# A change to a kernel

A Trainium2 kernel in raw Bass. Each change is traced through the code before it is run; then its result is given, and at the end why.

## The inputs

From the reference program:

~~~python
kernel_name = 'mk_adj_preln_d1_adj_128_6d1711'
_drawn_inputs = setup_inputs
def setup_inputs(seed: int = 0):
    np.random.seed(seed)
    _w = jnp.asarray
    def _rec_inputs():
        import jax
        import jax.numpy as jnp
        _gk = jax.random.key(seed)
        x = -9.806e-05 + 1 * jax.random.normal(jax.random.fold_in(_gk, 1), (8192, 128), jnp.float32)
        _w = (1.0 + jnp.arange(8192, dtype=jnp.float32)) ** -0.5
        _w = _w / _w.mean()
        _pij = jnp.clip(0.000488281 * _w[:, None] * _w[None, :], 0.0, 1.0)
        _a = jax.random.uniform(jax.random.fold_in(_gk, 2), (8192, 8192)) < _pij
        _a = jnp.logical_or(_a, jnp.eye(8192, dtype=bool))
        _af = _a.astype(jnp.float32)
        _af = _af * jax.random.uniform(jax.random.fold_in(_gk, 3), (8192, 8192), jnp.float32, 0.05, 1)
        adj = _af
        return x, adj
    x, adj = _rec_inputs()
    def _L0_gnn_setup():
        import jax, jax.numpy as jnp
        import numpy as np
        def _lap_mul(A, x):
            d = 1.0 / jnp.sqrt(jnp.sum(A, axis=-1))
            return d[:, None] * (A @ (d[:, None] * x))
        key = jax.random.key(seed)
        k1, k2, k3, k4, k5, k6 = jax.random.split(key, 6)
        N, D_IN, D_OUT = (4096, 128, 128)
        x = jax.random.normal(k1, (N, D_IN), dtype=jnp.float32)
        A = jax.random.uniform(k2, (N, N), dtype=jnp.float32)
        s1 = 1.0 / np.sqrt(D_IN)
        W1 = jax.random.uniform(k3, (D_IN, D_OUT), minval=-s1, maxval=s1, dtype=jnp.float32)
        b1 = jax.random.uniform(k4, (D_OUT,), minval=-s1, maxval=s1, dtype=jnp.float32)
        W2 = jax.random.uniform(k5, (D_IN, D_OUT), minval=-s1, maxval=s1, dtype=jnp.float32)
        b2 = jax.random.uniform(k6, (D_OUT,), minval=-s1, maxval=s1, dtype=jnp.float32)
        return {'x': x, 'A': A, 'W1': W1, 'b1': b1, 'W2': W2, 'b2': b2, 'sigma': 1, 'k': 4}
    _L0_gnn_all = _L0_gnn_setup()
    _L0_gnn_in = {k: v for k, v in _L0_gnn_all.items() if k in ('W1', 'b1', 'W2', 'b2', )}
    del _L0_gnn_all
    return {
        "x": x,
        "adj": adj,
        "L0_gnn_W1": _L0_gnn_in["W1"],
        "L0_gnn_b1": _L0_gnn_in["b1"],
        "L0_gnn_W2": _L0_gnn_in["W2"],
        "L0_gnn_b2": _L0_gnn_in["b2"],
    }
def setup_inputs(seed=0):
    import zlib
    import numpy as np
    out = dict(_drawn_inputs(seed))
    spreads = {}
    factors = {}
    for name, (base, spread) in spreads.items():
        noise = np.random.default_rng([zlib.crc32(name.encode()), seed]).standard_normal(out[name].shape)
        drawn = base * np.exp(spread * noise) if base else spread * noise
        out[name] = jnp.asarray(drawn.astype(out[name].dtype))
    for name, factor in factors.items():
        out[name] = (out[name] * factor).astype(out[name].dtype)
    return out
~~~

## The kernel

This version passes the check below. Parts that the changes do not touch are left out, as marked.

~~~python
from contextlib import ExitStack
import concourse.bass as bass
import concourse.mybir as mybir
import numpy as np
P = 128
N = 8192
D = 128
TILES = N // P
SLAB = 512
SLABS = N // SLAB
QT = SLAB // P
QUADS = TILES // QT
GROUPS = 8
SPG = SLABS // GROUPS
QPG = QUADS // GROUPS
PREPS = 4
# ... lines 17 to 19 left out
PARTS = 4
PART_QUADS = QUADS // PARTS
PART_TILES = TILES // PARTS
RING = 4
BLOCK = QT * SLAB
HALVES = 2
HALF = BLOCK // HALVES
# ... lines 27 to 38 stand in the diff
    AX = mybir.AxisListType
    ds = bass.ds
    x_tiles = x.rearrange("(t p) d -> p t d", p=P)
    out_tiles = out.rearrange("(t p) d -> p t d", p=P)
    hw2_tiles = hw2_table.rearrange("(t p) d -> p t d", p=P)
    w_tiles = w_table.rearrange("(t p) d -> p t d", p=P)
# ... lines 45 to 51 left out
    def mults_through(g, pos):
        return sum(mult for _, mult in order1(g)[:pos + 1])
    def mults_before(g):
        return sum(SPG * known(i) for i in range(g))
    MULTS1 = mults_before(GROUPS)
    READS1 = SLABS * QUADS
# ... lines 58 to 64 stand in the diff
    ADD_CREDIT = RING
    MULT_CREDIT = RING
    HALF_CREDIT = HALVES * RING
    TURN = 1
    ctx = ExitStack()
    with ctx:
        def sb(name, shape, dt=f32):
            return ctx.enter_context(nc.sbuf_tensor(name, shape, dt))
        def sem(name):
            return ctx.enter_context(nc.semaphore(name))
        place = [-(-nc.sbuf_base // 32) * 32]
        def room(nbytes):
            place[0] += nbytes
            return place[0] - nbytes
        def at(offset, name, shape, dt=f32):
            return nc.alloc_sbuf_tensor_at(name, shape, dt, offset=offset)
        def sb(name, shape, dt=f32):
            size = int(np.prod(shape[1:])) * {f32: 4, f32r: 4, u32: 4, bf16: 2}[dt]
            return at(room(-(-size // 32) * 32), name, shape, dt)
        r1 = room(4 * (N + PADT * P))
        xu = at(r1, "xu", [P, N])
        z_hi = at(r1, "z_hi", [P, N + PADT * P], f32r)
        w_hi = at(r1, "w_hi", [P, TILES, D], f32r)
# ... lines 88 to 95 left out
        z_lo = at(r2, "z_lo", [P, N + PADT * P], f32r)
        w_lo = at(r2, "w_lo", [P, TILES, D], f32r)
# ... lines 98 to 101 left out
        w_all = at(r3, "w_all", [P, TILES, D])
        r4 = room(4 * N)
        y_hi = at(r4, "y_hi", [P, TILES, D], f32r)
        row1 = at(r4, "row1", [P, N])
        gat = at(r4, "gat", [P, QT * TOPK * D])
        near = at(r4 + 8192, "near", [P, QT * D])
        oT = at(r4 + 10240, "oT", [P, SLAB])
# ... lines 109 to 119 stand in the diff
        d_row = at(r6 + 2048, "d_row", [P, SLAB])
        u_sum = at(r6 + 4096, "u_sum", [P, SLAB])
        z_slab = at(r6 + 6144, "z_slab", [P, SLAB])
        zsq = at(r6 + 8192, "zsq", [P, SLAB])
        rest = at(r6 + 10240, "rest", [P, SLAB])
        z2_hi = at(r6, "z2_hi", [P, 2, P], f32r)
        z2_lo = at(r6 + 1024, "z2_lo", [P, 2, P], f32r)
        v_all = at(r6 + 2048, "v_all", [P, PADT + TILES, TOPK])
        i_all = at(r6 + 3584, "i_all", [P, PADT + TILES, TOPK], u32)
        kern = at(r6 + 5120, "kern", [P, TILES, TOPK])
        gather_i = at(r6 + 6144, "gather_i", [P, QT * TOPK], u32)
        top_v = [at(r6 + 6272 + 32 * u, f"top_v{u}", [P, 8]) for u in range(2)]
        top_i = [at(r6 + 6336 + 32 * u, f"top_i{u}", [P, 8], u32) for u in range(2)]
        sq_mid = sb("sq_mid", [P, SLAB], bf16)
        ident = sb("ident", [P, P])
        ones = sb("ones", [P, P])
        neg_ones = sb("neg_ones", [P, P])
        part_rows = sb("part_rows", [P, P], bf16)
# ... lines 138 to 142 left out
        eps_dist = sb("eps_dist", [P, 1])
# ... lines 144 to 146 left out
        rowsum = sb("rowsum", [P, TILES])
        root = sb("root", [P, TILES])
        newton = sb("newton", [P, TILES])
        inverse = sb("inverse", [P, TILES])
        deg = sb("deg", [P, TILES])
        deg2 = sb("deg2", [P, TILES])
        near_sum = sb("near_sum", [P, TILES])
        nsq_col = sb("nsq_col", [P, TILES])
        sq_col = sb("sq_col", [P, TILES])
        assert place[0] <= nc.sbuf_usable_end
        xn = xu[:, :].rearrange("p (t d) -> p t d", d=D)
        psum = ctx.enter_context(nc.psum_tensor("psum", [P, 8 * SLAB], f32))
        def bank(i, n=1):
            return psum[:, i * SLAB:(i + n) * SLAB]
# ... lines 161 to 168 left out
        hi_made = sem("hi_made")
        lo_made = sem("lo_made")
        halves = sem("halves")
# ... lines 172 to 185 left out
        hw2_stored = sem("hw2_stored")
        hw2_loaded = sem("hw2_loaded")
        folded = sem("folded")
        rowsum_ps = sem("rowsum_ps")
        rowsum_saved = sem("rowsum_saved")
# ... lines 191 to 212 left out
        z2_made = sem("z2_made")
        score_ps = sem("score_ps")
        score_saved = sem("score_saved")
        clamped = sem("clamped")
        negated = sem("negated")
        max_found = sem("max_found")
        row_free = sem("row_free")
        top_saved = sem("top_saved")
        dist_made = sem("dist_made")
        kern_made = sem("kern_made")
        sum2_made = sem("sum2_made")
        root2_made = sem("root2_made")
        w_made = sem("w_made")
        w_hi_made = sem("w_hi_made")
        w_lo_made = sem("w_lo_made")
        w_stored = sem("w_stored")
        gather_i_made = sem("gather_i_made")
# ... lines 230 to 235 stand in the diff
        mix_step = sem("mix_step")
        outs_made = sem("outs_made")
        out_stored = sem("out_stored")
        waits_passed = sem("waits_passed")
        def wait_alone(eng, signal, value):
# ... lines 241 to 256 stand in the diff
            sp.dma_start(xn[:, 0:PREP_TILES, :], x_tiles[:, 0:PREP_TILES, :]).then_inc(x_loaded, 16)
            sp.dma_start(w12[:, 0, :], w1).then_inc(small_loaded, 16)
            sp.dma_start(w12[:, 1, :], w2).then_inc(small_loaded, 16)
            sp.dma_start(b1c[:, :], b1.rearrange("(p a) -> p a", a=1)).then_inc(small_loaded, 16)
            sp.wait_ge(row0_clear, 1)
            sp.dma_start(b2row[0:1, :], b2.rearrange("(a d) -> a d", a=1)).then_inc(small_loaded, 16)
            def load(slab, q, slot):
                sp.dma_start(ring[:, slot, :], at_blocks[slab, q, :, :]).then_inc(block_loaded[slot], 16)
# ... lines 265 to 280 left out
            def slot_free(this):
                wait_alone(sp, halves, this[0] * HALVES + (HALF_CREDIT - HALVES * (RING - 1)))
            sp.wait_ge(added, ADD_CREDIT + SLABS * ADDS)
            for k, (slab, q) in enumerate(blocks2):
                if k < RING:
                    sp.wait_ge(multiplied, MULT_CREDIT + MULTS1 - known(GROUPS - 1)
                               + mults_through(GROUPS - 1, k + QUADS - RING))
                else:
                    sp.wait_ge(halves, (k - RING + 1) * HALVES + HALF_CREDIT)
# ... lines 290 to 323 stand in the diff
                        store_out(slab - 2)
# ... lines 325 to 330 stand in the diff
            load_x(SLABS - 1)
            sp.wait_ge(outs_made, SLABS)
            store_out(SLABS - 1)
            sp.wait_ge(w_stored, 16 * PARTS)
            sp.wait_ge(out_stored, 16 * SLABS)
        @block.gpsimd
        def _(pool):
# ... lines 338 to 363 left out
            pool.wait_ge(z_made, SLABS)
            pool.wait_ge(sq_lo_made, SLABS)
            for u in range(2):
                nc.gpsimd.memset(top_v[u][:, :], 0.0).then_inc(tops_clear, 1)
                nc.gpsimd.memset(top_i[u][:, :], 0).then_inc(tops_clear, 1)
                for z2, z in ((z2_hi, z_hi), (z2_lo, z_lo)):
# ... lines 370 to 395 stand in the diff
                    pool.wait_ge(gathered, slab * (16 * GATHERS))
                    wait_alone(pool, near_made, slab * QT)
                nc.gpsimd.tensor_copy(gather_i[:, :],
                                      i_all[:, ds(slab * QT + PADT, QT), :].rearrange("p a k -> p (a k)")
                                      ).then_inc(gather_i_made, 1)
                wait_alone(pool, gather_i_made, slab + 1)
                for c in range(GATHERS):
                    nc.gpsimd.indirect_dma_start(
                        gat[:, c * D:(c + 1) * D], None, w_table[:, :],
                        bass.IndirectOffsetOnAxis(ap=gather_i[:, c:c + 1], axis=0)).then_inc(gathered, 16)
            gathers(0, True)
            with pool.Fori(1, SLABS) as slab:
                gathers(slab, False)
# ... lines 409 to 414 stand in the diff
            def root_of(slab):
                act.wait_ge(rowsum_ps, slab + (1 + TURN))
                nc.scalar.activation(root[:, 0:QT], row_ps[:, ds(slab * QT, QT)], ACT.Sqrt).then_inc(root_made, 1)
            def y_high(slab):
                wait_alone(act, y_made, slab + 1)
                nc.scalar.activation(y_hi[:, ds(slab * QT, QT), :], hw1[:, ds(slab * QT, QT), :],
                                     ACT.Copy).then_inc(y_hi_made, 1)
            def normalise(part):
                wait_alone(act, centred, part + 1)
# ... lines 424 to 426 left out
                nc.scalar.activation(std[:, :], var[:, :], ACT.Sqrt, bias=eps_ln[:, 0:1],
                                     scale=1.0 / D).then_inc(std_made, 1)
# ... lines 429 to 466 left out
            def high_parts(this):
                arrived(act, this)
                for hf in range(HALVES):
                    act.wait_ge(halves, this[0] * HALVES + (hf + HALF_CREDIT - HIGHS + 1))
                    nc.scalar.activation(a_hi[:, (HALVES * this[2] + hf) % HIGHS, :],
                                         ring[:, this[2], hf * HALF:(hf + 1) * HALF],
                                         ACT.Copy).then_inc(hi_made, 1)
# ... lines 474 to 487 left out
            for k in range(READS2 + 4):
# ... lines 489 to 496 left out
                if k - 1 in start2:
# ... lines 498 to 500 left out
                    if slab < SLABS:
                        if slab:
                            act.wait_ge(z_scaled, slab)
                        act.wait_ge(d_row_ps, slab + (1 + TURN))
# ... lines 505 to 546 stand in the diff
                    if pos == PART_QUADS + 1:
                        act.wait_ge(oT_ps, slab)
            last_pass(1, 1)
            with act.Fori(1, SLABS // 2) as pair:
# ... lines 551 to 554 left out
        def _(dve):
# ... lines 556 to 559 left out
            def step(ins):
                steps[0] += 1
                ins.then_inc(dve_step, 1)
                dve.wait_ge(dve_step, steps[0])
            def inverse_root(dst, src, rt, nt):
                step(nc.vector.reciprocal(dst, rt))
                step(nc.vector.tensor_tensor(nt, dst, dst, ALU.mult))
                step(nc.vector.tensor_tensor(nt, nt, src, ALU.mult))
                step(nc.vector.tensor_scalar(nt, nt, -0.5, 1.5, ALU.mult, ALU.add))
                step(nc.vector.tensor_tensor(dst, dst, nt, ALU.mult))
# ... lines 570 to 586 left out
            for g in range(GROUPS):
                prep = g * SPG < PREP_SLABS
                def sweep1(slab, first=False):
# ... lines 590 to 619 left out
                    nc.vector.tensor_tensor(half[:, :], acc[:, 0:BLOCK // 2], acc[:, BLOCK // 2:BLOCK],
                                            ALU.add).then_inc(folded, 1)
                    dve.wait_ge(folded, slab * 2 + (1 + TURN))
                    dve.wait_ge(rowsum_ps, slab + TURN)
                    nc.vector.tensor_tensor(colsum[:, :], half[:, 0:SLAB], half[:, SLAB:2 * SLAB],
                                            ALU.add).then_inc(folded, 1)
                if g == 0:
                    sweep1(0, True)
                with dve.Fori(max(SPG * g, 1), SPG * (g + 1)) as slab:
                    sweep1(slab)
# ... lines 630 to 636 stand in the diff
            def split_squares(slab):
                if slab:
                    dve.wait_ge(sq_lo_made, slab)
                dve.wait_ge(sq_hi_made, slab + 1)
                nc.vector.tensor_tensor(rest[:, :], bank(5), nsq[:, ds(slab * SLAB, SLAB)],
                                        ALU.subtract).then_inc(sq_rest, 1)
                dve.wait_ge(sq_mid_made, slab + 1)
                dve.wait_ge(sq_rest, slab + (1 + TURN))
                nc.vector.tensor_tensor(nsq[64:96, ds(slab * SLAB, SLAB)], rest[64:96, :], sq_mid[64:96, :],
                                        ALU.subtract).then_inc(sq_lo_made, 1)
# ... lines 647 to 671 left out
            for k in range(READS2 + 4):
# ... lines 673 to 679 left out
                if k == 2:
                    degrees(SLABS - 1)
                    nc.vector.tensor_copy(rowsum[:, :], row_ps).then_inc(rowsum_saved, 1)
# ... lines 683 to 685 left out
                    z_of(start2.index(k) - 1)
                if k - 1 in start2[1:]:
                    z_low(start2.index(k - 1) - 1)
# ... lines 689 to 714 stand in the diff
                rows_c = gat[:, c * TOPK * D:(c + 1) * TOPK * D]
                g3 = rows_c.rearrange("p (k d) -> p k d", d=D)
                weights = kern[:, ds(slab * QT + c, 1), :].rearrange("p t k -> p (t k)")
                nc.vector.tensor_tensor(g3, g3, weights.unsqueeze(2).to_broadcast([P, TOPK, D]),
                                        ALU.mult).then_inc(near_step, 1)
                wait_alone(dve, near_step, slab * QT + (c + 1))
                nc.vector.tensor_reduce(near[:, c * D:(c + 1) * D], rows_c.rearrange("p (k d) -> p d k", d=D),
                                        AX.X, ALU.add).then_inc(near_made, 1)
            def output(slab, stage):
                m3 = mix[:, :].rearrange("p (c d) -> p c d", d=D)
                if stage == 0:
                    dve.wait_ge(near_made, slab * QT + QT)
                    dve.wait_ge(oT_ps, slab + 1)
                    nc.vector.tensor_tensor(mix[:, :], bank(4), near[:, :], ALU.add).then_inc(mix_step, 1)
# ... lines 729 to 732 left out
                elif stage == 2:
                    dve.wait_ge(mix_step, slab * 3 + 2)
                    nc.vector.tensor_tensor(m3, m3, b2all[:, :].unsqueeze(1).to_broadcast([P, QT, D]),
                                            ALU.add).then_inc(mix_step, 1)
                else:
# ... lines 738 to 756 stand in the diff
                    if QUADS // 2 <= pos < QUADS // 2 + 4:
                        output(slab - 1, pos - QUADS // 2)
            last_pass(1)
            with dve.Fori(1, SLABS // 2) as pair:
# ... lines 761 to 767 left out
        def _(pe):
# ... lines 769 to 776 left out
            def prepare(b):
                pe.wait_ge(h_made, b + 1)
                for c in range(QT):
                    ins = nc.tensor.transpose(bank(4)[:, c * P:(c + 1) * P], hs[:, c, :], ident[:, :])
# ... lines 781 to 786 left out
            def product(dst, q, slot, first, last):
                for c in range(QT):
                    ins = nc.tensor.matmul(dst, hw1[:, q * QT + c, :], ring[:, slot, c * SLAB:(c + 1) * SLAB],
                                           start=first and c == 0, stop=last and c == QT - 1)
                ins.then_inc(multiplied, 1)
            for g in range(GROUPS):
                if g > 2:
                    pe.wait_ge(partial_saved, SPG * (g - 2))
                with pe.Fori(SPG * g, SPG * (g + 1)) as slab:
# ... lines 796 to 798 left out
                    dst = psum[:, ds((slab - SPG * g + SPG * (g % 2)) * SLAB, SLAB)]
# ... lines 800 to 804 left out
                    pe.wait_ge(folded, slab * 2 + (2 + TURN))
                    for c in range(QT):
                        ins = nc.tensor.matmul(row_ps[:, ds(slab * QT + c, 1)], colsum[:, c * P:(c + 1) * P],
                                               ones[:, 0:1], start=True, stop=True)
# ... lines 809 to 815 stand in the diff
                        cols = a_hi[:, (HALVES * this[2] + hf) % HIGHS, c * SLAB:(c + 1) * SLAB]
                        nc.tensor.matmul(dst, v_hi[:, t, :], cols, start=first and hf == 0 and c == 0, stop=False)
                        nc.tensor.matmul(dst, v_lo[:, t, :], cols, start=False, stop=False)
                    pe.wait_ge(lo_made, turn)
                    for c in range(QT // HALVES):
                        t = q * QT + hf * (QT // HALVES) + c
                        i = hf * HALF + c * SLAB
                        ins = nc.tensor.matmul(dst, v_hi[:, t, :], ring_lo[:, this[2], i:i + SLAB], start=False,
                                               stop=last and hf == HALVES - 1 and c == QT // HALVES - 1)
                    ins.then_inc(halves, 1)
            def squares(slab):
# ... lines 827 to 829 left out
                for c in range(QT):
                    ins = nc.tensor.matmul(bank(6)[:, c:c + 1], zsq[:, c * P:(c + 1) * P], neg_ones[:, 0:1],
# ... lines 832 to 834 left out
            for k in range(READS2 + 2):
                if k < READS2:
# ... lines 837 to 842 left out
                    split_product(bank(slab % 4), y_hi, y_lo, q, split2(k), first, last)
                    if first:
                        pe.wait_ge(diag_made, slab + 1)
                        pe.wait_ge(d_row_made, slab + TURN)
# ... lines 847 to 884 stand in the diff
                    last_pass(pair * 2 + odd, odd)
            transposes(SLABS - 1)
def kernel(x, adj, L0_gnn_W1, L0_gnn_b1, L0_gnn_W2, L0_gnn_b2):
    import concourse.bacc as bacc
    from concourse.bass_utils import run_bass_kernel_spmd
    at = np.asarray(adj).T.reshape(QUADS, QT, P, SLABS, SLAB)
    at = np.ascontiguousarray(at.transpose(3, 0, 2, 1, 4)).reshape(SLABS, QUADS, P, BLOCK)
    arrays = {
        "x": np.ascontiguousarray(x), "at_blocks": at,
        "w1": np.ascontiguousarray(L0_gnn_W1), "b1": np.ascontiguousarray(L0_gnn_b1),
        "w2": np.ascontiguousarray(L0_gnn_W2), "b2": np.ascontiguousarray(L0_gnn_b2),
    }
    nc = bacc.Bacc("TRN2", target_bir_lowering=False, num_devices=1, dynamic_dma_scratch_size=8192)
    f32 = mybir.dt.float32
# ... lines 899 to 905 stand in the diff
~~~

## The check

Each version is built for the chip and then run in the instruction-level simulator with its race detector on. The run must end, and the outputs must be finite and agree with the reference within bounds. A version can fail by a data race, a semaphore race, a deadlock, NaN or inf, wrong values, a read of memory that it has not written, or a refusal by the build. The simulator fills memory that was never written with NaN and refuses most reads of bytes that still belong to an earlier tile.

## Change 1, to the kernel above

~~~diff
--- before.py
+++ after.py
@@ -27,12 +27,18 @@
 HIGHS = 4
 TOPK = 4
 PADT = 2
-QUARTER = 2048
-QUARTERS = N // QUARTER
+CHUNKS = (((4, False, True), (3, True, False), (4, False, True), (3, True, False), (2, False, False)),
+          ((3, True, True), (4, False, True), (3, True, False), (4, False, False), (2, True, False)))
+NCHUNKS = len(CHUNKS[0])
+CLAMPS = 2
+assert all(sum(c[0] for c in cs) == SLABS and sum(c[2] for c in cs) == CLAMPS for cs in CHUNKS)
+EARLY = PART_TILES + 4
+EARLY_SLABS = (TILES - EARLY) // QT
+LAST_QUADS = QUADS - PART_QUADS
 EPS_LN = 1e-5
 EPS_DIST = 1e-10
 SLOPE = 0.1
-def build(nc, x, at_blocks, w1, b1, w2, b2, out, w_table, hw2_table):
+def build(nc, x, at_blocks, w1, b1, w2, b2, out, w_table, hw2_table, partials):
     f32, f32r, bf16, u32 = mybir.dt.float32, mybir.dt.float32r, mybir.dt.bfloat16, mybir.dt.uint32
     ALU = mybir.AluOpType
     ACT = mybir.ActivationFunctionType
@@ -58,7 +64,8 @@
     blocks2 = [(slab, q) for slab in range(SLABS) for q in range(known(slab // SPG), QUADS)]
     start2 = [[b[0] for b in blocks2].index(slab) for slab in range(SLABS)] + [len(blocks2)]
     READS2 = len(blocks2)
-    assert READS1 % RING == 0 and READS2 % RING == 0
+    READS3 = SLABS * PART_QUADS
+    assert READS1 % RING == 0 and READS2 % RING == 0 and PART_QUADS == RING == QT
     ADDS = QUADS - 1
     GATHERS = QT * TOPK
     CONSTANTS = 12
@@ -109,11 +116,15 @@
         xs = at(r4 + 12288, "xs", [P, QT * D])
         mix = at(r4 + 14336, "mix", [P, QT * D])
         outs = at(r4 + 16384, "outs", [P, QT * D])
+        part_in = at(r4 + 18432, "part_in", [P, SLAB])
         rows = [row0, row1]
         r5 = room(4 * RING * BLOCK)
         ring = at(r5, "ring", [P, RING, BLOCK])
         ring_lo = at(r5, "ring_lo", [P, RING, BLOCK], f32r)
-        a_hi = sb("a_hi", [P, HIGHS, HALF], f32r)
+        ra = room(4 * HIGHS * HALF)
+        a_hi = at(ra, "a_hi", [P, HIGHS, HALF], f32r)
+        w_first = at(ra, "w_first", [P, PART_TILES, D])
+        part_out = at(ra + 8192, "part_out", [P, SLAB])
         nsq = sb("nsq", [P, N], bf16)
         r6 = room(6 * 4 * SLAB)
         diag = at(r6, "diag", [P, SLAB])
@@ -230,6 +241,9 @@
         gathered = sem("gathered")
         near_step = sem("near_step")
         near_made = sem("near_made")
+        part_saved = sem("part_saved")
+        part_stored = sem("part_stored")
+        part_loaded = sem("part_loaded")
         oT_made = sem("oT_made")
         oT_ps = sem("oT_ps")
         xs_loaded = sem("xs_loaded")
@@ -241,16 +255,29 @@
             eng.wait_ge(signal, value)
             eng.sem_inc(waits_passed, 1)
         def split2(k):
-            return k, 16 * ((READS1 + k) // RING + 1), k % RING
+            return k, 16 * ((READS1 + k) // RING + 1), k % RING, k
+        def early(slab, pos):
+            return (slab * PART_QUADS + (READS2 + pos),
+                    slab * (16 * PART_QUADS // RING) + 16 * ((READS1 + READS2 + pos) // RING + 1), pos % RING)
         def split3(slab, pos):
-            return (slab * QUADS + (READS2 + pos),
-                    slab * (16 * QUADS // RING) + 16 * ((READS1 + READS2 + pos) // RING + 1), pos % RING)
+            return (slab * LAST_QUADS + (READS2 + READS3 + pos),
+                    slab * (16 * LAST_QUADS // RING) + 16 * ((READS1 + READS2 + READS3 + pos) // RING + 1),
+                    pos % RING, slab * LAST_QUADS + (READS2 + pos))
         def arrived(eng, this):
             eng.wait_ge(block_loaded[this[2]], this[1])
         def arrived1(eng, slab, pos):
             eng.wait_ge(block_loaded[pos % RING], slab * (16 * QUADS // RING) + 16 * (pos // RING + 1))
         def products_done(eng, count):
             eng.wait_ge(halves, count * HALVES + HALF_CREDIT)
+        def each_tile(eng, tile):
+            with eng.Fori(0, PART_TILES // 2 + 1) as pair:
+                for u in range(2):
+                    tile(lambda k, c=0, u=u: pair * (2 * k) + (u * k + c), u)
+            for t in range(PART_TILES + 2, EARLY):
+                tile(lambda k, c=0, t=t: t * k + c, t % 2, single=t)
+            with eng.Fori(0, EARLY_SLABS) as slab:
+                for q in range(QT):
+                    tile(lambda k, c=0, q=q: slab * (QT * k) + ((EARLY + q) * k + c), q % 2, slab=slab, q=q)
         block = ctx.enter_context(nc.Block())
         @block.sync
         def _(sp):
@@ -290,34 +317,49 @@
                 load(slab, q, k % RING)
             def reload(slab, pos):
                 slot_free(split3(slab, pos))
-                load(slab, pos, pos % RING)
-            for pos in range(RING):
-                slot_free(split3(0, pos))
-                load(0, pos, pos)
-            sp.wait_ge(hw2_stored, 16 * PREPS)
-            sp.wait_ge(row_free, 2 + TILES - 1)
-            sp.dma_start(w_all[:, :, :], hw2_tiles).then_inc(hw2_loaded, 16)
+                load(slab, PART_QUADS + pos, pos % RING)
+            def load_early(slab):
+                for pos in range(PART_QUADS):
+                    slot_free(early(slab, pos))
+                    load(slab, pos, pos)
             def store_w(part):
                 sp.wait_ge(w_made, part + 1)
                 t = slice(part * PART_TILES, (part + 1) * PART_TILES)
-                sp.dma_start(w_tiles[:, t, :], w_all[:, t, :]).then_inc(w_stored, 16)
+                sp.dma_start(w_tiles[:, t, :], w_all[:, t, :] if part else w_first[:, :, :]).then_inc(w_stored, 16)
             def load_x(slab):
                 sp.dma_start(xs[:, :].rearrange("p (c d) -> p c d", d=D),
                              x_tiles[:, ds(slab * QT, QT), :]).then_inc(xs_loaded, 16)
             def store_out(slab):
                 sp.dma_start(out_tiles[:, ds(slab * QT, QT), :],
                              outs[:, :].rearrange("p (c d) -> p c d", d=D)).then_inc(out_stored, 16)
+            def load_part(slab):
+                sp.dma_start(part_in[:, :], partials[:, ds(slab * SLAB, SLAB)]).then_inc(part_loaded, 16)
+            load_early(0)
+            sp.wait_ge(hw2_stored, 16 * PREPS)
+            sp.dma_start(w_first[:, :, :], hw2_tiles[:, 0:PART_TILES, :]).then_inc(hw2_loaded, 16)
             store_w(0)
+            with sp.Fori(1, EARLY_SLABS + 2) as slab:
+                load_early(slab)
+            sp.wait_ge(row_free, 2 + TILES - 1)
+            sp.dma_start(w_all[:, PART_TILES:, :], hw2_tiles[:, PART_TILES:, :]).then_inc(hw2_loaded, 16)
+            with sp.Fori(EARLY_SLABS + 2, SLABS - 1) as slab:
+                load_early(slab)
             for part in range(1, PARTS):
                 store_w(part)
-                for pos in range(PART_QUADS * part, PART_QUADS * (part + 1)):
-                    reload(0, pos)
-            for pos in range(QUADS):
+            load_early(SLABS - 1)
+            for pos in range(LAST_QUADS):
+                reload(0, pos)
+            sp.wait_ge(part_stored, 16 * (SLABS + TURN))
+            load_part(0)
+            for pos in range(LAST_QUADS):
                 reload(1, pos)
-                if pos == QUADS // 4:
+                if pos == PART_QUADS:
                     load_x(0)
+                if pos == PART_QUADS + 3:
+                    sp.wait_ge(oT_ps, 1)
+                    load_part(1)
             with sp.Fori(2, SLABS) as slab:
-                for pos in range(QUADS):
+                for pos in range(LAST_QUADS):
                     reload(slab, pos)
                     if pos == PART_QUADS:
                         wait_alone(sp, outs_made, slab - 1)
@@ -325,6 +367,9 @@
                     if pos == PART_QUADS + 2:
                         wait_alone(sp, out_stored, (slab - 1) * 16)
                         load_x(slab - 1)
+                    if pos == PART_QUADS + 3:
+                        wait_alone(sp, oT_ps, slab)
+                        load_part(slab)
             sp.wait_ge(outs_made, SLABS - 1)
             store_out(SLABS - 2)
             sp.wait_ge(out_stored, 16 * (SLABS - 1))
@@ -370,26 +415,28 @@
                     zt = z[:, u * P:(u + 1) * P].bitcast(f32)
                     nc.gpsimd.tensor_tensor(z2[:, u, :], zt, zt, ALU.add).then_inc(z2_made, 1)
             pool.wait_ge(tops_clear, 4)
-            with pool.Fori(0, TILES // 2) as pair:
-                for u in range(2):
-                    wait_alone(pool, row_free, pair * 2 + (u + 1))
-                    nc.gpsimd.tensor_copy(v_all[:, ds(pair * 2 + u, 1), :].rearrange("p a k -> p (a k)"),
-                                          top_v[u][:, 0:TOPK])
-                    nc.gpsimd.tensor_copy(i_all[:, ds(pair * 2 + u, 1), :].rearrange("p a k -> p (a k)"),
-                                          top_i[u][:, 0:TOPK])
-                    for q in range(0, QUARTERS, 2):
-                        wait_alone(pool, score_saved, pair * (2 * QUARTERS) + (u * QUARTERS + q + 1 + 2))
-                        part = rows[u][:, q * QUARTER:(q + 1) * QUARTER]
+            def tile(at_tile, u, slab=None, q=None, single=None):
+                wait_alone(pool, row_free, at_tile(1, 1))
+                for kept, found in ((v_all, top_v), (i_all, top_i)):
+                    nc.gpsimd.tensor_copy(kept[:, ds(at_tile(1), 1), :].rearrange("p a k -> p (a k)"),
+                                          found[u][:, 0:TOPK]).then_inc(top_saved, 1)
+                start = 0
+                for i, (size, _, mine) in enumerate(CHUNKS[u]):
+                    if mine:
+                        wait_alone(pool, score_saved, at_tile(NCHUNKS, i + 1 + 2))
+                        part = rows[u][:, start * SLAB:(start + size) * SLAB]
                         nc.gpsimd.tensor_scalar(part, part, 0.0, None, ALU.min).then_inc(clamped, 1)
-                    wait_alone(pool, score_ps, pair * (2 * QUARTERS) + (u + 1) * QUARTERS)
-                    for z2, z in ((z2_hi, z_hi), (z2_lo, z_lo)):
-                        zt = z[:, ds(pair * (2 * P) + (u + 2) * P, P)].bitcast(f32)
-                        nc.gpsimd.tensor_tensor(z2[:, u, :], zt, zt, ALU.add).then_inc(z2_made, 1)
-            pool.wait_ge(row_free, TILES + 2)
+                    start += size
+                wait_alone(pool, score_ps, at_tile(NCHUNKS, NCHUNKS))
+                for z2, z in ((z2_hi, z_hi), (z2_lo, z_lo)):
+                    zt = z[:, ds(at_tile(P, 2 * P), P)].bitcast(f32)
+                    nc.gpsimd.tensor_tensor(z2[:, u, :], zt, zt, ALU.add).then_inc(z2_made, 1)
+            each_tile(pool, tile)
             for u in range(2):
+                pool.wait_ge(row_free, TILES + 1 + u)
                 nc.gpsimd.tensor_copy(v_all[:, TILES + u, :], top_v[u][:, 0:TOPK]).then_inc(top_saved, 1)
                 nc.gpsimd.tensor_copy(i_all[:, TILES + u, :], top_i[u][:, 0:TOPK]).then_inc(top_saved, 1)
-            pool.wait_ge(top_saved, 4)
+            pool.wait_ge(top_saved, 2 * (PADT + TILES))
             pool.wait_ge(w_stored, 16 * PARTS)
             def gathers(slab, first):
                 if not first:
@@ -409,6 +456,8 @@
         @block.scalar
         def _(act):
             act.sem_inc(d_row_made, TURN)
+            act.sem_inc(part_saved, TURN)
+            act.sem_inc(part_stored, 16 * TURN)
             act.wait_ge(const_made, CONSTANTS)
             act.wait_ge(b2_ps, 1)
             nc.scalar.activation(b2all[:, :], bank(4)[:, 0:D], ACT.Copy).then_inc(b2_made, 1)
@@ -505,42 +554,66 @@
                         nc.scalar.activation(d_row[:, :], bank(4), ACT.Copy).then_inc(d_row_made, 1)
             act.wait_ge(sq_lo_made, SLABS)
             act.sem_inc(score_saved, 2)
-            with act.Fori(0, TILES // 2) as pair:
-                for u in range(2):
-                    def negate(q):
-                        act.wait_ge(score_saved, pair * (2 * QUARTERS) + (u * QUARTERS + q + 1 + 2))
-                        part = rows[u][:, q * QUARTER:(q + 1) * QUARTER]
-                        nc.scalar.activation(part, part, ACT.Copy, scale=-1.0).then_inc(negated, 1)
-                    act.wait_ge(row_free, pair * 2 + (u + 1))
-                    for q in range(QUARTERS):
-                        wait_alone(act, score_ps, pair * (2 * QUARTERS) + (u * QUARTERS + q + 1))
-                        odd = q % 2
-                        nc.scalar.activation(rows[u][:, q * QUARTER:(q + 1) * QUARTER], bank(4 * odd, 4),
-                                             ACT.Relu if odd else ACT.Identity, scale=-1.0 if odd else 1.0,
-                                             bias=(sq_col if odd else nsq_col)[:, ds(pair * 2 + u, 1)]
-                                             ).then_inc(score_saved, 1)
-                        if q == 2:
-                            negate(1)
-                    negate(3)
-            act.wait_ge(top_saved, 4)
-            kv = kern[:, :, :].rearrange("p t k -> p (t k)")
-            nc.scalar.activation(kv, v_all[:, PADT:, :].rearrange("p t k -> p (t k)"), ACT.Sqrt,
-                                 bias=eps_dist[:, 0:1], scale=-1.0).then_inc(dist_made, 1)
-            act.wait_ge(dist_made, 1)
-            nc.scalar.activation(kv, kv, ACT.Exp, scale=-0.5).then_inc(kern_made, 1)
-            act.wait_ge(sum2_made, 1)
-            nc.scalar.activation(root[:, :], rowsum[:, :], ACT.Sqrt).then_inc(root2_made, 1)
-            for part in range(PARTS):
+            def similarities(t):
+                kv = kern[:, t, :].rearrange("p t k -> p (t k)")
+                nc.scalar.activation(kv, v_all[:, PADT + t.start:PADT + t.stop, :].rearrange("p t k -> p (t k)"),
+                                     ACT.Sqrt, bias=eps_dist[:, 0:1], scale=-1.0).then_inc(dist_made, 1)
+                act.wait_ge(dist_made, 1 + (t.start > 0))
+                nc.scalar.activation(kv, kv, ACT.Exp, scale=-0.5).then_inc(kern_made, 1)
+            def roots(t):
+                act.wait_ge(sum2_made, 1 + (t.start > 0))
+                nc.scalar.activation(root[:, t], rowsum[:, t], ACT.Sqrt).then_inc(root2_made, 1)
+            def save_part(slab, ps):
+                wait_alone(act, halves, slab * (PART_QUADS * HALVES)
+                           + ((READS2 + PART_QUADS) * HALVES + HALF_CREDIT))
+                wait_alone(act, part_stored, slab * 16 + 16 * TURN)
+                nc.scalar.activation(part_out[:, :], ps, ACT.Copy).then_inc(part_saved, 1)
+                wait_alone(act, part_saved, slab + (1 + TURN))
+                act.dma_start(partials[:, ds(slab * SLAB, SLAB)], part_out[:, :]).then_inc(part_stored, 16)
+            def tile(at_tile, u, slab=None, q=None, single=None):
+                def negate(i):
+                    act.wait_ge(score_saved, at_tile(NCHUNKS, i + 1 + 2))
+                    start = sum(c[0] for c in CHUNKS[u][:i])
+                    part = rows[u][:, start * SLAB:(start + CHUNKS[u][i][0]) * SLAB]
+                    nc.scalar.activation(part, part, ACT.Copy, scale=-1.0).then_inc(negated, 1)
+                if single == PART_TILES + 2:
+                    act.wait_ge(top_saved, 2 * (PADT + PART_TILES))
+                    similarities(slice(0, PART_TILES))
+                if single == PART_TILES + 3:
+                    roots(slice(0, PART_TILES))
+                act.wait_ge(row_free, at_tile(1, 1))
+                start = 0
+                for i, (size, upper, pools) in enumerate(CHUNKS[u]):
+                    wait_alone(act, score_ps, at_tile(NCHUNKS, i + 1))
+                    nc.scalar.activation(rows[u][:, start * SLAB:(start + size) * SLAB], bank(4 * upper, size),
+                                         ACT.Identity if pools else ACT.Relu, scale=1.0 if pools else -1.0,
+                                         bias=(nsq_col if pools else sq_col)[:, ds(at_tile(1), 1)]
+                                         ).then_inc(score_saved, 1)
+                    if i and not CHUNKS[u][i - 1][2]:
+                        negate(i - 1)
+                    start += size
+                negate(NCHUNKS - 1)
+                if q == QT - 1:
+                    save_part(slab, bank(7))
+            each_tile(act, tile)
+            act.wait_ge(top_saved, 2 * (PADT + TILES))
+            similarities(slice(PART_TILES, TILES))
+            roots(slice(PART_TILES, TILES))
+            for part in range(1, PARTS):
                 t = slice(part * PART_TILES, (part + 1) * PART_TILES)
                 act.wait_ge(w_made, part + 1)
                 nc.scalar.activation(w_hi[:, t, :], w_all[:, t, :], ACT.Copy).then_inc(w_hi_made, 1)
-                for pos in range(PART_QUADS * part, PART_QUADS * (part + 1)):
-                    high_parts(split3(0, pos))
+            with act.Fori(EARLY_SLABS, SLABS) as slab:
+                save_part(slab, psum[:, ds((slab - EARLY_SLABS + 3) * SLAB, SLAB)])
+            act.wait_ge(part_stored, 16 * (SLABS + TURN))
+            act.wait_ge(w_stored, 16)
+            for pos in range(LAST_QUADS):
+                high_parts(split3(0, pos))
             def out_to_sbuf(slab, odd):
-                products_done(act, slab * QUADS + (READS2 + QUADS))
+                products_done(act, slab * LAST_QUADS + (READS2 + READS3 + LAST_QUADS))
                 nc.scalar.activation(oT[:, :], bank(odd), ACT.Copy).then_inc(oT_made, 1)
             def last_pass(slab, odd):
-                for pos in range(QUADS):
+                for pos in range(LAST_QUADS):
                     high_parts(split3(slab, pos))
                     if pos == 1:
                         out_to_sbuf(slab - 1, 1 - odd)
@@ -630,7 +703,7 @@
             def low_parts(this):
                 for hf in range(HALVES):
                     here = slice(hf * HALF, (hf + 1) * HALF)
-                    dve.wait_ge(hi_made, this[0] * HALVES + (hf + 1))
+                    dve.wait_ge(hi_made, this[3] * HALVES + (hf + 1))
                     nc.vector.tensor_tensor(ring_lo[:, this[2], here], ring[:, this[2], here],
                                             a_hi[:, (HALVES * this[2] + hf) % HIGHS, :].bitcast(f32),
                                             ALU.subtract).then_inc(lo_made, 1)
@@ -689,26 +762,46 @@
             dve.wait_ge(sq_lo_made, SLABS)
             dve.wait_ge(tops_clear, 4)
             dve.sem_inc(row_free, 2)
-            with dve.Fori(0, TILES // 2) as pair:
-                for u in range(2):
-                    dve.wait_ge(negated, pair * QUARTERS + (u + 1) * (QUARTERS // 2))
-                    wait_alone(dve, clamped, pair * QUARTERS + (u + 1) * (QUARTERS // 2))
-                    nc.vector.max(top_v[u][:, :], rows[u][:, :]).then_inc(max_found, 1)
-                    wait_alone(dve, max_found, pair * 2 + (u + 1))
-                    nc.vector.max_index(top_i[u][:, :], top_v[u][:, :], rows[u][:, :]).then_inc(row_free, 1)
-            dve.wait_ge(kern_made, 1)
-            dve.wait_ge(rowsum_saved, 1)
-            step(nc.vector.tensor_reduce(near_sum[:, :], kern[:, :, :], AX.X, ALU.add))
-            nc.vector.tensor_tensor(rowsum[:, :], rowsum[:, :], near_sum[:, :], ALU.add).then_inc(sum2_made, 1)
-            dve.wait_ge(sum2_made, 1)
-            dve.wait_ge(root2_made, 1)
-            inverse_root(deg2[:, :], rowsum[:, :], root[:, :], newton[:, :])
-            dve.wait_ge(hw2_loaded, 16)
+            def degrees2(t):
+                dve.wait_ge(root2_made, 1 + (t.start > 0))
+                inverse_root(deg2[:, t], rowsum[:, t], root[:, t], newton[:, t])
+            def sums2(t):
+                dve.wait_ge(kern_made, 1 + (t.start > 0))
+                step(nc.vector.tensor_reduce(near_sum[:, t], kern[:, t, :], AX.X, ALU.add))
+                nc.vector.tensor_tensor(rowsum[:, t], rowsum[:, t], near_sum[:, t], ALU.add).then_inc(sum2_made, 1)
+                dve.wait_ge(sum2_made, 1 + (t.start > 0))
+            def tile(at_tile, u, slab=None, q=None, single=None):
+                if single == PART_TILES + 2:
+                    dve.wait_ge(rowsum_saved, 1)
+                    sums2(slice(0, PART_TILES))
+                if single == PART_TILES + 3:
+                    degrees2(slice(0, PART_TILES))
+                    dve.wait_ge(hw2_loaded, 16)
+                    scale_w(0)
+                dve.wait_ge(negated, at_tile(NCHUNKS - CLAMPS, NCHUNKS - CLAMPS))
+                wait_alone(dve, clamped, at_tile(CLAMPS, CLAMPS))
+                nc.vector.max(top_v[u][:, :], rows[u][:, :]).then_inc(max_found, 1)
+                wait_alone(dve, max_found, at_tile(1, 1))
+                nc.vector.max_index(top_i[u][:, :], top_v[u][:, :], rows[u][:, :]).then_inc(row_free, 1)
             def scale_w(part):
                 t = slice(part * PART_TILES, (part + 1) * PART_TILES)
-                nc.vector.tensor_tensor(w_all[:, t, :], w_all[:, t, :],
-                                        deg2[:, t].unsqueeze(2).to_broadcast([P, PART_TILES, D]),
+                w = w_all[:, t, :] if part else w_first[:, :, :]
+                nc.vector.tensor_tensor(w, w, deg2[:, t].unsqueeze(2).to_broadcast([P, PART_TILES, D]),
                                         ALU.mult).then_inc(w_made, 1)
+            def low_w(part):
+                t = slice(part * PART_TILES, (part + 1) * PART_TILES)
+                dve.wait_ge(w_hi_made, part)
+                nc.vector.tensor_tensor(w_lo[:, t, :], w_all[:, t, :], w_hi[:, t, :].bitcast(f32),
+                                        ALU.subtract).then_inc(w_lo_made, 1)
+            each_tile(dve, tile)
+            sums2(slice(PART_TILES, TILES))
+            degrees2(slice(PART_TILES, TILES))
+            dve.wait_ge(hw2_loaded, 32)
+            for part in range(1, PARTS):
+                scale_w(part)
+                if part > 1:
+                    low_w(part - 1)
+            low_w(PARTS - 1)
             def neighbour(slab, c):
                 if c == 0:
                     dve.wait_ge(gathered, slab * (16 * GATHERS) + 16 * GATHERS)
@@ -738,19 +831,10 @@
                     dve.wait_ge(mix_step, slab * 3 + 3)
                     dve.wait_ge(xs_loaded, slab * 16 + 16)
                     nc.vector.tensor_tensor(outs[:, :], mix[:, :], xs[:, :], ALU.add).then_inc(outs_made, 1)
-            scale_w(0)
-            scale_w(1)
-            for part in range(PARTS):
-                t = slice(part * PART_TILES, (part + 1) * PART_TILES)
-                dve.wait_ge(w_hi_made, part + 1)
-                nc.vector.tensor_tensor(w_lo[:, t, :], w_all[:, t, :], w_hi[:, t, :].bitcast(f32),
-                                        ALU.subtract).then_inc(w_lo_made, 1)
-                for pos in range(PART_QUADS * part, PART_QUADS * (part + 1)):
-                    low_parts(split3(0, pos))
-                if part + 2 < PARTS:
-                    scale_w(part + 2)
+            for pos in range(LAST_QUADS):
+                low_parts(split3(0, pos))
             def last_pass(slab):
-                for pos in range(QUADS):
+                for pos in range(LAST_QUADS):
                     low_parts(split3(slab, pos))
                     if 2 <= pos < 2 + QT:
                         neighbour(slab - 1, pos - 2)
@@ -809,7 +893,7 @@
                     ins.then_inc(rowsum_ps, 1)
             def split_product(dst, v_hi, v_lo, q, this, first, last):
                 for hf in range(HALVES):
-                    turn = this[0] * HALVES + (hf + 1)
+                    turn = this[3] * HALVES + (hf + 1)
                     pe.wait_ge(hi_made, turn)
                     for c in range(QT // HALVES):
                         t = q * QT + hf * (QT // HALVES) + c
@@ -847,38 +931,60 @@
                         nc.tensor.matmul(bank(4), ones[:, :], diag[:, :], start=True, stop=True).then_inc(d_row_ps, 1)
                 if k - 1 in start2[1:]:
                     squares(start2.index(k - 1) - 1)
-            with pe.Fori(0, TILES // 2) as pair:
-                for u in range(2):
-                    pe.wait_ge(z2_made, pair * 4 + (u + 1) * 2)
-                    for q in range(QUARTERS):
-                        pe.wait_ge(score_saved, pair * (2 * QUARTERS) + (u * QUARTERS + q + 1))
-                        cols = [slice(j, j + SLAB) for j in range(q * QUARTER, (q + 1) * QUARTER, SLAB)]
-                        for c, j in enumerate(cols):
-                            nc.tensor.matmul(bank(4 * (q % 2) + c), z2_hi[:, u, :], z_hi[:, j], start=True, stop=False)
-                            nc.tensor.matmul(bank(4 * (q % 2) + c), z2_hi[:, u, :], z_lo[:, j], start=False, stop=False)
-                        for c, j in enumerate(cols):
-                            nc.tensor.matmul(bank(4 * (q % 2) + c), z2_lo[:, u, :], z_hi[:, j], start=False, stop=False)
-                        for c, j in enumerate(cols):
-                            ins = nc.tensor.matmul(bank(4 * (q % 2) + c), part_rows[:, :],
-                                                   nsq[:, j], start=False, stop=True)
-                        ins.then_inc(score_ps, 1)
+            def early_product(dst, slab, q):
+                this = early(slab, q)
+                arrived(pe, this)
+                for c in range(QT):
+                    ins = nc.tensor.matmul(dst, w_first[:, q * QT + c, :], ring[:, this[2], c * SLAB:(c + 1) * SLAB],
+                                           start=q == 0 and c == 0, stop=q == PART_QUADS - 1 and c == QT - 1)
+                ins.then_inc(halves, HALVES)
+            def tile(at_tile, u, slab=None, q=None, single=None):
+                pe.wait_ge(z2_made, at_tile(2, 2))
+                start = 0
+                for i, (size, upper, _) in enumerate(CHUNKS[u]):
+                    if i == 3 and slab is not None:
+                        if q == 0:
+                            pe.wait_ge(part_saved, slab + TURN)
+                        early_product(bank(7), slab, q)
+                    pe.wait_ge(score_saved, at_tile(NCHUNKS, i + 1))
+                    cols = [slice((start + c) * SLAB, (start + c + 1) * SLAB) for c in range(size)]
+                    for c, j in enumerate(cols):
+                        nc.tensor.matmul(bank(4 * upper + c), z2_hi[:, u, :], z_hi[:, j], start=True, stop=False)
+                        nc.tensor.matmul(bank(4 * upper + c), z2_hi[:, u, :], z_lo[:, j], start=False, stop=False)
+                    for c, j in enumerate(cols):
+                        nc.tensor.matmul(bank(4 * upper + c), z2_lo[:, u, :], z_hi[:, j], start=False, stop=False)
+                    for c, j in enumerate(cols):
+                        ins = nc.tensor.matmul(bank(4 * upper + c), part_rows[:, :],
+                                               nsq[:, j], start=False, stop=True)
+                    ins.then_inc(score_ps, 1)
+                    start += size
+                if single == EARLY - 1:
+                    pe.wait_ge(w_made, 1)
+            each_tile(pe, tile)
+            pe.wait_ge(score_saved, 2 + TILES * NCHUNKS)
+            pe.wait_ge(part_saved, EARLY_SLABS + TURN)
+            with pe.Fori(EARLY_SLABS, SLABS) as slab:
+                for q in range(PART_QUADS):
+                    early_product(psum[:, ds((slab - EARLY_SLABS + 3) * SLAB, SLAB)], slab, q)
             def transposes(slab, first=False):
                 pe.wait_ge(oT_made, slab + 1)
                 if not first:
                     pe.wait_ge(outs_made, slab)
+                pe.wait_ge(part_loaded, slab * 16 + 16)
                 for c in range(QT):
-                    ins = nc.tensor.transpose(bank(4)[:, c * P:(c + 1) * P], oT[:, c * P:(c + 1) * P], ident[:, :])
+                    here = slice(c * P, (c + 1) * P)
+                    nc.tensor.matmul(bank(4)[:, here], oT[:, here], ident[:, :], start=True, stop=False)
+                    ins = nc.tensor.matmul(bank(4)[:, here], part_in[:, here], ident[:, :], start=False, stop=True)
                 ins.then_inc(oT_ps, 1)
             def last_pass(slab, odd, first=False):
-                for pos in range(QUADS):
-                    split_product(bank(odd), w_hi, w_lo, pos, split3(slab, pos), pos == 0, pos == QUADS - 1)
+                for pos in range(LAST_QUADS):
+                    split_product(bank(odd), w_hi, w_lo, PART_QUADS + pos, split3(slab, pos), pos == 0,
+                                  pos == LAST_QUADS - 1)
                     if pos == PART_QUADS - 1:
                         transposes(slab - 1, first)
-            pe.wait_ge(score_saved, 2 + TILES * QUARTERS)
-            for pos in range(QUADS):
-                if pos % PART_QUADS == 0:
-                    pe.wait_ge(w_lo_made, pos // PART_QUADS + 1)
-                split_product(bank(0), w_hi, w_lo, pos, split3(0, pos), pos == 0, pos == QUADS - 1)
+            pe.wait_ge(w_lo_made, PARTS - 1)
+            for pos in range(LAST_QUADS):
+                split_product(bank(0), w_hi, w_lo, PART_QUADS + pos, split3(0, pos), pos == 0, pos == LAST_QUADS - 1)
             last_pass(1, 1, True)
             with pe.Fori(1, SLABS // 2) as pair:
                 for odd in range(2):
@@ -899,7 +1005,8 @@
     aps = {k: nc.dram_tensor(k, list(a.shape), f32, kind="ExternalInput").ap() for k, a in arrays.items()}
     out = nc.dram_tensor("out", [N, D], f32, kind="ExternalOutput").ap()
     w_table = nc.dram_tensor("w_table", [N, D], f32, kind="Internal").ap()
+    partials = nc.dram_tensor("partials", [P, N], f32, kind="Internal").ap()
     hw2_table = nc.dram_tensor("hw2_table", [N, D], f32, kind="Internal").ap()
-    build(nc, **aps, out=out, w_table=w_table, hw2_table=hw2_table)
+    build(nc, **aps, out=out, w_table=w_table, hw2_table=hw2_table, partials=partials)
     r = run_bass_kernel_spmd(nc, [arrays], core_ids=[0])
     return r.results[0]["out"]
~~~

### Trace

1. Hunks in order.
- Constants: `CHUNKS`, `CLAMPS`, `EARLY`=20, `EARLY_SLABS`=11, `LAST_QUADS`=12, `READS3`=64; argument `partials`.
- Memory: `part_in` at r4+18432; `w_first` and `part_out` laid over `a_hi`.
- Semaphores: `part_saved`, `part_stored`, `part_loaded`.
- Helpers: `split2` and `split3` gain a fourth field; `early` and `each_tile` are new.
- SP: early block loads, `w_first` load, stores split, partial loads.
- Pool: chunked clamps, `top_saved` on every tile.
- ACT: credits, chunked evacuation, two-part similarities and roots, `save_part`, shorter last pass.
- DVE: two-part sums and degrees, `w_first` scaling, `low_w`.
- PE: `early_product` into bank 7 and banks 3 to 7, transposes as matmul pairs into bank 4, 12 quads in the last pass.
- Kernel: DRAM `partials`.

2. Does `each_tile` cover 64 tiles? Nine pairs give 0 to 17, singles give 18 and 19, and 11 slabs of four give 20 to 63. In the slab loop, `at_tile(k, c)` is (4*slab+20+q)*k+c, and 20 is even, so `q % 2` keeps the row parity.

3. Chunks: u=0 is lower, upper, lower, upper, lower; u=1 is the reverse. Sizes sum to 16 in each. Upper chunks have size 3 at most, so they use banks 4 to 6 and leave bank 7 alone. PE chunk m waits for `score_saved` m+1, with two as credit, so chunk m-2 is evacuated. That holds for m=0, 100 and 319. Non-pool chunks number three per tile: u=0 negates 1, 3, 4 and u=1 negates 2, 3, 4. DVE waits for 3 `negated` and 2 `clamped` per tile, which matches.

4. Similarities at tile 18: `top_saved` must reach 36, two increments for each of Pool tiles 0 to 17. Row 17 of `v_all` is tile 15, so the slice 2 to 17 is complete. Pool tile 17 needs `row_free` 18, which is DVE tile 15. DVE stops at tile 18 only after finishing tile 17, so there is no cycle. Counts 1 and 2 serve `dist_made`, `kern_made`, `sum2_made` and `root2_made`.

5. May `w_first` overwrite `a_hi`? `slot_free(early(0,3))` asks for halves 2*(READS2+3)+2 = 2*READS2+8. Less the credit of 8, all pass-2 products are done, together with the DVE reads before them. `w_first` takes 8192 of 16384 bytes and `part_out` the next 2048. DVE scales after `hw2_loaded` 16, and PE waits for `w_made` 1 at tile 19.

6. Early products: slab s, position q has number READS2+4s+q, and each adds 2 to `halves`. Bank 7 starts slab 0 with `part_saved` at credit 1, and slab 1 waits for 2. ACT saves after the last tile of the slab, when the four products already precede PE's last chunks. After the tiles, slabs 11 to 15 take banks 3 to 7, behind `score_saved` 322 and `part_saved` 12. These order both score reads and the bank 7 read.

7. Can SP block? `Fori(1, 13)` includes `load_early(12)`, whose first slot needs product 44, slab 11. That slab was loaded by trip 11, and PE runs it after the tiles with no need of `w_all`. SP then waits for `row_free` 65, which frees row 0 after tile 62. Trips 13 and 14, three stores and `load_early(15)` follow. The stores need `w_made` 4, and DVE depends there on ACT's `w_hi_made`, which precedes ACT's tail saves. No deadlock.

8. Last pass: `split3(0,0)` has number READS2+64 and slots repeat every 4 blocks. `block_loaded` rises by 48 per slab, as written. The fourth field skips the 64 early products, for which no `hi_made` or `lo_made` increment exists. PE and DVE both use it. `output` stages sit at positions 8 to 11, inside 12.

9. Transposes: each 128-column group opens with start, then adds `part_in`. The next group's start clears bits, not data, per the Trainium skill's PSUM page, and the previous group is closed. The partial has layout [D, SLAB], the same as `oT`, so the sum is right. Bank 4's earlier save is before `oT_made` on ACT.

10. `partials`: SP waits for `part_stored` 272 = 16 credit + 256 before `load_part(0)`. Later loads wait for `oT_ps`. Each ACT store waits for the preceding one. The credit makes `part_stored` 16 before its first DMA, although the Trainium skill's DMA page says such a semaphore must be 0 at first DMA use. The increment precedes every use on ACT, so the count is consistent, but the rule is not kept.

11. Who protects the `w_first` bytes from the last pass? ACT has `act.wait_ge(w_stored, 16)` and then `high_parts(split3(0, 0))`, which writes `a_hi` slot 0, the same bytes. The reader that this wait covers is `store_w(0)`. By then ACT has passed `part_stored` 272, which includes slab 15. That slab needs `load_early(SLABS - 1)`, issued after `store_w(1)`, `store_w(2)` and `store_w(3)`. All four stores therefore have been issued on `w_stored` before ACT's wait is met.

12. Is store 0 complete before store 1 is issued? SP waits only for `w_made`, slots and `row_free` between them. The waits on `w_stored` are Pool's 64, SP's 64 at the end and this 16. None of these three orders store 0 before the others. The DMA page states that completion is not FIFO per issuing engine, and that two DMAs sharing a semaphore can fill each other's count. Thus, if the slot waits do not put store 0 first, increments of stores 1 to 3 can meet the value 16 while store 0 still reads `w_first`. The old code waited only for the full total of 64.

13. Compare `hw2_loaded`: the second load is issued after `row_free` 65, and DVE passed its wait for 16 at tile 19. That one is ordered. `part_loaded` and `part_stored` have at most one DMA in flight. Only `w_stored` is left in doubt.

14. Remaining places. `part_in` lies in row 1's area, and ACT's wait for `top_saved` 132 puts the final max search before it. `w_hi` over `z_hi` follows the same wait. Gathers still wait for 64. Operands of `early_product` are f32 on both sides, like `product`. SBUF grows by nothing.

15. Weighing: arithmetic, banks and progress hold. The likely fault is the partial wait on `w_stored`, if the slot waits leave it open to increments of the later stores. The nonzero start of `part_stored` is a second point on a semaphore: it does not keep the DMA page's rule. In time the first store ends long before, so values would come out right, and a miss depends on how strictly same-queue completions are ordered. The forecast is a semaphore race, with a real chance of passing.

Verdict before the run: it fails with a semaphore race (chance of passing: 48 in 100).

### Result

The version passed the check.

## Why change 1 passed

A near version deadlocked:

~~~text
DeadlockException: Deadlock detected!
simulate(): machine quiescent with 54 timeline(s) still parked — deadlock:
  core 0 I-12415: parked on SemWait { wait: SyncWait { sync_type: semaphore, id: 110, ant_name: Some("hi_made"), wait_mode: sem_ge_imm, wait_value: Some(417), wait_reg: None }, receive_overhead_ns: 29 }
  core 0 I-1243
~~~

From that version to this one:

~~~diff
--- before.py
+++ after.py
@@ -256,5 +256,5 @@
             eng.sem_inc(waits_passed, 1)
         def split2(k):
-            return k, 16 * ((READS1 + k) // RING + 1), k % RING
+            return k, 16 * ((READS1 + k) // RING + 1), k % RING, k
         def early(slab, pos):
             return (slab * PART_QUADS + (READS2 + pos),
@@ -263,5 +263,5 @@
             return (slab * LAST_QUADS + (READS2 + READS3 + pos),
                     slab * (16 * LAST_QUADS // RING) + 16 * ((READS1 + READS2 + READS3 + pos) // RING + 1),
-                    pos % RING)
+                    pos % RING, slab * LAST_QUADS + (READS2 + pos))
         def arrived(eng, this):
             eng.wait_ge(block_loaded[this[2]], this[1])
@@ -704,5 +704,5 @@
                 for hf in range(HALVES):
                     here = slice(hf * HALF, (hf + 1) * HALF)
-                    dve.wait_ge(hi_made, this[0] * HALVES + (hf + 1))
+                    dve.wait_ge(hi_made, this[3] * HALVES + (hf + 1))
                     nc.vector.tensor_tensor(ring_lo[:, this[2], here], ring[:, this[2], here],
                                             a_hi[:, (HALVES * this[2] + hf) % HIGHS, :].bitcast(f32),
@@ -894,5 +894,5 @@
             def split_product(dst, v_hi, v_lo, q, this, first, last):
                 for hf in range(HALVES):
-                    turn = this[0] * HALVES + (hf + 1)
+                    turn = this[3] * HALVES + (hf + 1)
                     pe.wait_ge(hi_made, turn)
                     for c in range(QT // HALVES):
~~~

The easiest place to break was the count on `hi_made` and `lo_made`. Early products run straight from `ring` and end in `ins.then_inc(halves, HALVES)`. No `high_parts` or `low_parts` runs for those 64 blocks, so `halves` advances by 128 while `hi_made` and `lo_made` stand still. One block number can no longer serve all three counts. The fourth field, `slab * LAST_QUADS + (READS2 + pos)`, leaves `READS3` out, and both `dve.wait_ge(hi_made, this[3] * HALVES + (hf + 1))` and PE's `turn` use it.

The near version used `this[0]` in both. Its message shows a wait for `hi_made` at 417. That equals 2*(READS2+64)+1 if `READS2` is 144, a value inferred because the lines defining `known` are left out. Pass 2 would then leave `hi_made` at 288. ACT's `high_parts` waits on `halves` for its slots, which PE cannot raise while it waits, so the count stalls far below 417. The parked instruction is likely DVE's or PE's first wait of the last pass; the message does not name its engine. With the fourth field the same wait asks for 289, which ACT's first half supplies. The rule comes from the code: a wait's value must count only increments that are really issued.

The trace in hindsight. Step 15 went wrong in its forecast. Step 12 read `act.wait_ge(w_stored, 16)` as open to any of four stores in flight. The skill's DMA page does say that shared counts can fill early and that completion is not FIFO. Step 12 did not follow the slot waits between the stores back to the blocks loaded after `store_w(0)` on the same queue, and step 15 turned step 12 into a forecast of how the checker judges several DMAs from one queue on one semaphore, which no printed line settles. The run reported no race there. The passing version has this partial wait, though much work separates `store_w(0)` from the later stores.

Step 10's remark on `act.sem_inc(part_stored, 16 * TURN)` also concerns the passing version and was not reported.

Step 8 reached the place where the near version failed and gave the right reason. Step 14's "SBUF grows by nothing" fits the printed allocations, since `w_first` and `part_out` overlay `a_hi`.

To carry over. When a change adds blocks that skip one stage of a pipeline but still advance another stage's semaphore, recount each semaphore's waits from its own increments instead of one shared block number.
